# A change to a kernel

A Trainium2 kernel in raw Bass. Each change is traced through the code before it is run; then its result is given, and at the end why.

## The inputs

From the reference program:

~~~python
kernel_name = 'mk_macaron_d4_jaxref_r8_4f9ed2'
~~~

The reference program's inputs, by name, type and shape:

~~~text
L0_attn_x: float32 [4, 256, 256]
L0_attn_w_qkv: float32 [256, 768]
L0_attn_w_out: float32 [256, 256]
L0_attn_ln_scale: float32 [16]
L0_attn_ln_bias: float32 [16]
L0_ffn_lut: float32 [16]
L0_ffn_gate_idx: int32 [688, 256]
L0_ffn_up_idx: int32 [688, 256]
L0_ffn_down_idx: int32 [256, 688]
L1_attn_freqs: float32 [256, 32, 2]
L1_attn_wq_w: float32 [2048, 256]
L1_attn_wq_b: float32 [2048]
L1_attn_wkv_a_w: float32 [64, 256]
L1_attn_wkv_b_w: float32 [4096, 64]
L1_attn_norm_w: float32 [64]
L1_attn_out_w: float32 [256, 2048]
L1_attn_out_b: float32 [256]
L1_ffn_W_router: float32 [256, 8]
L1_ffn_We_gate: float32 [8, 256, 176]
L1_ffn_We_up: float32 [8, 256, 176]
L1_ffn_We_down: float32 [8, 176, 256]
L1_ffn_Ws_gate: float32 [256, 352]
L1_ffn_Ws_up: float32 [256, 352]
L1_ffn_Ws_down: float32 [352, 256]
L2_attn_Wq: float32 [256, 2048]
L2_attn_Wk: float32 [256, 2048]
L2_attn_Wv: float32 [256, 2048]
L2_attn_Wa: float32 [256, 16]
L2_attn_ba: float32 [16]
L2_attn_Wb: float32 [256, 16]
L2_attn_bb: float32 [16]
L2_attn_Wg: float32 [256, 2048]
L2_attn_Wo: float32 [2048, 256]
L2_attn_qcw: float32 [2048, 4]
L2_attn_qcb: float32 [2048]
L2_attn_kcw: float32 [2048, 4]
L2_attn_kcb: float32 [2048]
L2_attn_vcw: float32 [2048, 4]
L2_attn_vcb: float32 [2048]
L2_attn_ln_w: float32 [128]
L2_attn_ln_b: float32 [128]
L2_ffn_gate_w: float32 [64, 256]
L2_ffn_gate_up_proj: float32 [64, 256, 192]
L2_ffn_down_proj: float32 [64, 96, 256]
L2_ffn_shared_gate_w: float32 [192, 256]
L2_ffn_shared_up_w: float32 [192, 256]
L2_ffn_shared_down_w: float32 [256, 192]
L3_attn_wq: float32 [256, 256]
L3_attn_wk: float32 [256, 64]
L3_attn_wv: float32 [256, 64]
L3_attn_wo: float32 [256, 256]
L3_attn_wiq: float32 [256, 16]
L3_attn_wik: float32 [256, 16]
L3_attn_cwa: float32 [16]
L3_attn_cwb: float32 [16]
L3_ffn_w_up_q: int32 [1024, 256]
L3_ffn_w_up_scale: float32 [1024, 4]
L3_ffn_b_up: float32 [1024]
L3_ffn_w_up_lora_a: float32 [256, 16]
L3_ffn_w_up_lora_b: float32 [16, 1024]
L3_ffn_w_down_q: int32 [256, 1024]
L3_ffn_w_down_scale: float32 [256, 16]
L3_ffn_b_down: float32 [256]
L3_ffn_w_down_lora_a: float32 [1024, 16]
L3_ffn_w_down_lora_b: float32 [16, 256]
~~~

## The kernel

This version passes the check below. Parts that the changes do not touch are left out, as marked.

~~~python
import math
from contextlib import ExitStack
import concourse.bass as bass
from concourse import mybir
ALU = mybir.AluOpType
ACT = mybir.ActivationFunctionType
F32 = mybir.dt.float32
I32 = mybir.dt.int32
BF16 = mybir.dt.bfloat16
AX_X = mybir.AxisListType.X
AX_XY = mybir.AxisListType.XY
P = 128
# ... lines 13 to 15 left out
KC = D // P
HALF = 512
# ... lines 18 to 34 left out
    def sem(self, name):
        s = self.nc.alloc_semaphore(f"{self.name}_{name}_{self.seen}")
        self.sems.append(s)
        return s
# ... lines 39 to 52 left out
        self.xnT = sb("xnT", [P, KC, TOKENS])
# ... lines 54 to 56 left out
        self.before = sb("before", [P, P])
        self.upto = sb("upto", [P, P])
        self.after = sb("after", [P, P])
# ... lines 60 to 82 left out
        filled = st.sem("filled")
# ... lines 84 to 111 left out
def norm_stage(nc, core, kept=None, prefetch=None, x_loaded=None):
# ... lines 113 to 253 left out
def l0_decode_ffn_stage(nc, core, name, w, lut, in_idx, out_idx, idle=None):
# ... lines 255 to 440 left out
HEAD = 16
# ... lines 442 to 530 left out
def turn_stage(nc, core, name, src, chunks, dst, affine=None):
# ... lines 532 to 594 left out
def l0_head_norm_stage(nc, core, qk, wt, folded):
    PER = 2
    STEPS = TILES // PER
    ROWS = PER * 2 * HEADS
    with Stage(nc, "head_norm") as st:
# ... lines 600 to 611 left out
        scaled = st.sem("scaled")
# ... lines 613 to 639 left out
        def _(pe):
# ... lines 641 to 655 left out
            for g in range(4):
                for i in range(2):
                    p = 2 * g + i
                    for c in range(KC):
                        for e in range(2):
                            h = 2 * p + e
                            at = (i * KC + c) * P + e * LATENT
# ... lines 663 to 722 left out
def l0_attention(nc, core, held, head_rows, affine, wt, folded):
    WIDE = 32
    GROUP = P // HEAD
    ROWS = P // WIDE
    with ExitStack() as ctx:
# ... lines 728 to 737 left out
        with Stage(nc, "l0_heads") as st:
# ... lines 739 to 761 left out
            PAIRS = BATCH * HEADS // 2
# ... lines 763 to 823 left out
            def _(act):
                def take(m):
                    act.wait_ge(summed, m + 1)
                    if m >= 2:
                        act.wait_ge(turned, m - 1)
                    act.copy(raw[m % 2][:], ps_o[:, 0:SEQ]).then_inc(raw_ready, 1)
# ... lines 830 to 839 left out
            def _(dve):
                def normalise(m):
# ... lines 842 to 848 left out
                    at = ROWS * HEAD * group
                    dst = o[:, 2 * b:2 * b + 2, at:at + ROWS * HEAD].rearrange("p t (j d) -> p t j d", j=ROWS)
                    for t in range(2):
                        last = dve.tensor_tensor(dst[:, t], sums[:, t, :, 0:HEAD],
# ... lines 853 to 902 left out
def l1_experts_stage(nc, core, name, t, xn, rows, results, held, idle):
    E = EXPERTS1
# ... lines 905 to 910 left out
    with Stage(nc, name) as st:
# ... lines 912 to 920 left out
        nth = st.sb("nth", [P, TILES, E])
# ... lines 922 to 959 left out
        w_loaded = st.sem("w_loaded")
# ... lines 961 to 1041 left out
        def _(pe):
# ... lines 1043 to 1051 left out
            def shared_out_of(n):
# ... lines 1053 to 1055 left out
                for r in range(2):
                    at = slice((2 * n + r) * P, (2 * n + r + 1) * P)
# ... lines 1058 to 1122 left out
            pe.wait_ge(w_loaded, 32)
# ... lines 1124 to 1135 left out
        def _(act):
            act.activation(spare[:], core.half_col[:], ACT.Exp).then_inc(table_ready, 1)
            for i in range(0, TILES, TILES // 2):
                act.copy(xn_second[:, i:i + TILES // 2, 0:D], xn[:, i:i + TILES // 2, 0:D]).then_inc(copied, 1)
# ... lines 1140 to 1160 left out
        def _(dve):
# ... lines 1162 to 1216 left out
            for s in range(SHARED):
                h, u = s // UNITS1, s % UNITS1
                at = slice(h * HALF, (h + 1) * HALF)
# ... lines 1220 to 1240 left out
            def take_x(i):
                dve.wait_ge(x_turned, i + 1)
                if i >= 2:
                    dve.wait_ge(up_filled, i - 1)
                dve.tensor_copy(xsT[i % 2][:], bank_x[i % 2][:, 0:KC * P].rearrange("p (c s) -> p c s", c=KC))\
                    .then_inc(x_ready, 1)
                if i % CHUNK == 0:
                    chunk = chunks[i // CHUNK]
                    at = slice(chunk.start, chunk.stop)
                    dve.tensor_scalar(put_at[:, at], xs[:, at, D], NOWHERE, None, ALU.add).then_inc(put_ready, 1)
# ... lines 1251 to 1274 left out
LATENT = 64
# ... lines 1276 to 1310 left out
def l1_latent_stage(nc, core, wt, lat, latT):
    with Stage(nc, "latent") as st:
# ... lines 1313 to 1362 left out
        def _(dve):
# ... lines 1364 to 1373 left out
            for e in range(2):
                last = dve.tensor_tensor(lat[:, :, e, :], plain[:], gain, ALU.mult)
            last.then_inc(lat_ready, 1)
# ... lines 1377 to 1390 left out
def wide_project_stage(nc, core, name, oT, project, early, heads, l3):
    w_up, w_down, up_q, up_scale, up_a, up_b, down_q, down_scale, down_a, down_b = l3
    with Stage(nc, name) as st:
        late = [st.sb(f"w{i}", [P, 4, KC, DH2]) for i in range(2)]
# ... lines 1395 to 1413 left out
        scaled = st.sem("scaled")
        block = st.block()
        per = project.per
        G = P // BLOCK3
        @block.sync
        def _(sp):
# ... lines 1420 to 1424 left out
            for c in range(KC):
                for j in range(G):
                    sp.dma_start(s_up[j * BLOCK3:(j + 1) * BLOCK3, c, :],
                                 up_scale[G * c + j].partition_broadcast(BLOCK3)).then_inc(up_loaded, 16)
# ... lines 1429 to 1434 left out
        def _(pe):
# ... lines 1436 to 1441 left out
            for half in range(2):
                some = range(half * heads // 2, (half + 1) * heads // 2)
                for i in (2 * half, 2 * half + 1):
                    pe.wait_ge(project.loaded[i], 16)
# ... lines 1446 to 1463 left out
        def _(dve):
# ... lines 1465 to 1469 left out
            dve.wait_ge(up_loaded, 16 * (1 + KC * G))
            dve.scalar_tensor_tensor(out=w_up[:], in0=q_up[:], scalar=-7.5, in1=s_up[:],
                                     op0=ALU.add, op1=ALU.mult).then_inc(scaled, 1)
            dve.wait_ge(down_loaded, 16 * (1 + G))
            dve.scalar_tensor_tensor(out=w_down[:], in0=q_down[:], scalar=-7.5, in1=s_down[:],
                                     op0=ALU.add, op1=ALU.mult).then_inc(scaled, 1)
            add(range(TILES // 2))
            dve.wait_ge(scaled, 1)
# ... lines 1478 to 1483 left out
            dve.wait_ge(scaled, 2)
# ... lines 1485 to 1517 left out
def l1_attention(nc, core, wt, b_out, idle):
    UNITS = PAIRS1 * BATCH
    with ExitStack() as ctx:
# ... lines 1521 to 1527 left out
        with Stage(nc, "l1_heads") as st:
# ... lines 1529 to 1572 left out
            def _(pe):
                def project(j):
                    if j > 0:
                        pe.wait_ge(q_ready, j)
                    for c in range(KC):
                        mm = pe.matmul(ps_q[:], q_fold[:, j // 2, c, :],
                                       core.xnT[:, c, (j % 2) * HALF:(j % 2 + 1) * HALF],
                                       start=(c == 0), stop=(c == KC - 1))
                    mm.then_inc(q_done, 1)
# ... lines 1582 to 1611 left out
                def turn_o(n):
                    pe.wait_ge(o_ready, n + 1)
                    for q in range(2):
                        tr = pe.transpose(ps_o[n % 2][:, 1, q * P:(q + 1) * P],
                                          o[n % 2][:, q].rearrange("p e n -> p (e n)"), core.ident[:])
                    tr.then_inc(o_turned, 1)
# ... lines 1618 to 1632 left out
            def _(act):
# ... lines 1634 to 1640 left out
                def exps(m):
# ... lines 1642 to 1647 left out
                    for j, (lo, hi) in enumerate(PARTS):
                        at = 2 * j + m % 2
                        act.activation(e[m % 4][:, lo:hi], logit[m % 4][:, lo:hi], ACT.Exp,
                                       bias=shift[:, m % 4, j:j + 1], scale=-1.0,
                                       accum_out=total[:, n % 4, at:at + 1]).then_inc(exp_done, 1)
                def take_o(n):
                    p, b = n // BATCH, n % BATCH
                    act.wait_ge(o_turned, n + 1)
                    act.copy(oT[:, p, b * SEQ:(b + 1) * SEQ], ps_o[n % 2][:, 1, :]).then_inc(o_copied, 1)
# ... lines 1657 to 1712 left out
LOG_BEFORE, LOG_UPTO, B, NEG_B, NEG_BG, TO_END, FROM_START = range(7)
COLUMNS = 7
def l2_decay_stage(nc, core, weights, bias, table, rows_out):
    with Stage(nc, "decay") as st:
# ... lines 1717 to 1732 left out
        z_ready = st.sem("z_ready")
# ... lines 1734 to 1766 left out
        def _(act):
            act.wait_ge(z_ready, 1)
# ... lines 1769 to 1779 left out
        def _(dve):
# ... lines 1781 to 1784 left out
            dve.tensor_tensor(z[:], ps[:], row[:].unsqueeze(1).broadcast_to([P, TILES, 2 * HEADS2]), ALU.add)\
                .then_inc(z_ready, 1)
            dve.wait_ge(z_ready, 1)
# ... lines 1788 to 1807 left out
LEVELS2 = 4
def l2_fill_counts():
    order = {f"p{half}": [] for half in range(2)}
    order.update({f"b{c}{i}": [] for c in range(2) for i in range(3)})
    for h in range(-1, HEADS2):
        p, more = h + 1, h + 1 < HEADS2
# ... lines 1814 to 1820 stand in the diff
            order[f"p{half}"] += [("o", h - 1)] if h >= 1 else []
            order[f"p{half}"] += [("v", p), ("g", p)] if more else []
        if more:
            order["b11"] += [("kk", p)]
            order["b10"] += [("kk", p)]
        if h >= 0:
            order["b01"] += [("u", h)]
            order["b02"] += [("state", h)]
# ... lines 1829 to 1837 stand in the diff
    for half in range(2):
        order[f"p{half}"] += [("o", HEADS2 - 1)]
    return {(bank, what, h): n + 1 for bank, uses in order.items() for n, (what, h) in enumerate(uses)}
def l2_heads_stage(nc, core, w_heads, conv_heads, table, rows, ln_w, ln_b, oT, w, spare, project):
    LEVELS = LEVELS2
    BK = P // 4
    WIDE = P // 2
    TOP, LOW = slice(0, WIDE), slice(WIDE, P)
    BLOCKS = [slice(q * BK, (q + 1) * BK) for q in range(P // BK)]
    B0, B1, B2, B3 = BLOCKS
    PAIR = 2 * P + BK
    SY = BATCH
# ... lines 1850 to 1856 stand in the diff
        conv = [st.sb(f"conv{b}", [P, 3, TAPS + 1]) for b in range(2)]
        row = st.sb("row", [P, BATCH, CHUNKS2, P])
        gain = st.sb("gain", [P, 1])
        offset = st.sb("offset", [P, 1])
        log_scale = st.sb("log_scale", [P, 1])
# ... lines 1862 to 1869 left out
        first_of = [st.sb(f"first{c}", [P, 2 * PAIR + 2 * P]) for c in range(2)]
        mz = [st.sb(f"mz{c}", [P, SY, 2, BK]) for c in range(2)]
        mt = [st.sb(f"mt{c}", [P, SY, BK]) for c in range(2)]
# ... lines 1873 to 1875 left out
        Y = [st.sb(f"y{c}", [P, SY, P]) for c in range(2)]
        qk = [st.sb(f"qk{c}", [P, SY, P]) for c in range(2)]
        bv = [st.sb(f"bv{c}", [P, SY, DH2]) for c in range(2)]
# ... lines 1879 to 1889 left out
        ps_p = [st.ps(f"ps_p{i}", [P, HALF]) for i in range(2)]
        bank = [[st.ps(f"bank{c}{i}", [P, SY, P]) for i in range(3)] for c in range(2)]
        tile_of_bank = {f"b{c}{i}": bank[c][i] for c in range(2) for i in range(3)}
# ... lines 1893 to 1895 left out
        w_loaded = [st.sem(f"w_loaded{b}") for b in range(2)]
        row_loaded = st.sem("row_loaded")
        filled = {x: st.sem(f"filled_{x}") for x in ("p0", "p1", "b00", "b01", "b02", "b10", "b11", "b12")}
        read = {x: st.sem(f"read_{x}") for x in ("p0", "p1", "b00", "b01", "b02", "b10", "b11", "b12")}
        conv_step = st.sem("conv_step")
        feat_ready = [st.sem(f"feat_ready{i}") for i in range(3)]
        gate_ready = st.sem("gate_ready")
# ... lines 1903 to 1909 stand in the diff
        rstd_ready = st.sem("rstd_ready")
        eps_added = st.sem("eps_added")
        on_ready = st.sem("on_ready")
        shaped_ready = st.sem("shaped_ready")
        gated = st.sem("gated")
# ... lines 1915 to 1919 left out
        def m_first(c, s):
            at = s // 2 * PAIR + s % 2 * P
            return first_of[c][:, at:at + P]
        def first_and_eye(c, s, q):
            at, eye_at = s // 2 * PAIR + s % 2 * P + q.start, s // 2 * PAIR + 2 * P
            both = first_of[c][q, at:2 * eye_at - at].rearrange("p (a n) -> p a n", a=2)
            return both[:, :, 0:BK]
        eye = first_of[0][:, 2 * P:PAIR]
# ... lines 1928 to 1936 left out
        def _(sp):
            sp.dma_start(gain[:], ln_w.rearrange("(d a) -> d a", a=1)).then_inc(rows_loaded, 16)
            sp.dma_start(offset[:], ln_b.rearrange("(d a) -> d a", a=1)).then_inc(rows_loaded, 16)
            def load_weights(p):
# ... lines 1941 to 1944 left out
                sp.dma_start(conv[b][:], conv_heads[p]).then_inc(w_loaded[b], 16)
                sp.dma_start(w[b][:], w_heads[p]).then_inc(w_loaded[b], 16)
# ... lines 1947 to 1960 left out
            for b in range(2):
                sp.wait_ge(filled["p1"], nth["p1", "g", HEADS2 - 2 + b])
                project.load(sp, b, w[b])
        @block.tensor
        def _(pe):
            def begin(name, what, h):
# ... lines 1967 to 2021 stand in the diff
                        mm = pe.matmul(bank[c][0][above, s, 0:BK], m_first(c, s)[below, above], Y[c][below, s, below],
                                       start=True, stop=True)
# ... lines 2024 to 2029 stand in the diff
                        pe.matmul(bank[c][1][q, s, 0:BK], z[c][q, s, 0:BK], w32[c][q, s, :], start=True, stop=True)
                    mm = pe.matmul(bank[c][1][B1, s, 0:BK], w32[c][B0, s, :], z[c][B0, s, 0:BK], start=True, stop=True)
                mm.then_inc(filled[f"b{c}1"], 1)
            def outer_w(c, h):
                pe.wait_ge(low_ready[c], h + 1)
                begin(f"b{c}0", "w64", h)
                for s in S:
                    mm = pe.matmul(bank[c][0][TOP, s, 0:WIDE], m_first(c, s)[LOW, TOP], Y[c][LOW, s, LOW],
                                   start=True, stop=True)
                mm.then_inc(filled[f"b{c}0"], 1)
            def corner(c, h):
# ... lines 2041 to 2045 left out
            def query_key(c, h):
                if c == 0:
                    pe.wait_ge(feat_ready[Q], h + 1)
                begin(f"b{c}2", "qk", h)
                for s in S:
                    mm = pe.matmul(bank[c][2][:, s, :], cols(feat[K][h % 2], c, s), cols(feat[Q][h % 2], c, s),
                                   start=True, stop=True)
                mm.then_inc(filled[f"b{c}2"], 1)
            def turn(name, what, h, source):
                begin(name, what, h)
                for s in S:
# ... lines 2057 to 2063 stand in the diff
                turn("b02", "k_end", h, lambda s: cols(feat[K][h % 2], 0, s))
            def key_key(c, p):
                if c == 0:
                    pe.wait_ge(feat_ready[K], p + 1)
                begin(KK_BANK[c], "kk", p)
                for s in S:
# ... lines 2070 to 2083 stand in the diff
                for j in range(4):
                    tr = pe.transpose(ps_p[half][:, j * P:(j + 1) * P], on[:, 4 * half + j, :], core.ident[:])
                tr.then_inc(filled[f"p{half}"], 1)
            def multiply(name, what, h, lhsT, rhs):
                begin(name, what, h)
                for s in S:
                    mm = pe.matmul(tile_of_bank[name][:, s, :], lhsT(s), rhs(s), start=True, stop=True)
                mm.then_inc(filled[name], 1)
            for which, what in ((K, "k"), (Q, "q"), (V, "v"), (G, "g")):
                for half in range(2):
                    project(0, which, what, half)
# ... lines 2095 to 2121 stand in the diff
                    turn_o(h - 1, 0)
                if more:
# ... lines 2124 to 2145 stand in the diff
                if more:
                    key_key(1, p)
                pe.wait_ge(read["b01"], nth["b01", "u", h])
                multiply("b02", "state", h, lambda s: k_end[:, s, :], lambda s: u[0][:, s, :])
                multiply("b00", "o", h, lambda s: qk[0][:, s, :], lambda s: u[0][:, s, :])
                pe.wait_ge(read["b02"], nth["b02", "state", h])
# ... lines 2152 to 2166 stand in the diff
        def _(act):
            def take(p, which, what, half):
                b = p % 2
                if p >= 1:
                    act.wait_ge(feat_ready[which], p)
                act.wait_ge(filled[f"p{half}"], nth[f"p{half}", what, p])
                src = ps_p[half][:].rearrange("p (s n) -> p s n", n=SEQ)
                act.copy(padded[which][:, 2 * half:2 * half + 2, PAD:], src)
                act.activation(taps[which][:, 2 * half:2 * half + 2, :], src, ACT.Identity,
                               bias=conv[b][:, which, TAPS:TAPS + 1],
                               scale=conv[b][:, which, TAPS - 1:TAPS]).then_inc(read[f"p{half}"], 1)
            def silu(p, which):
                act.wait_ge(conv_step, conv_count(p, which, TAPS - 2))
                if which == V:
                    if p >= 1:
                        act.wait_ge(filled["b12"], nth["b12", "v", p - 1])
                elif p >= 2:
                    act.wait_ge(filled["b12"], nth["b12", "qs", p - 2])
                act.activation(feat[which][p % 2][:], taps[which][:].rearrange("p s n -> p (s n)"), ACT.Silu)\
                    .then_inc(feat_ready[which], 1)
            def take_gate(p, half):
# ... lines 2188 to 2190 left out
                act.activation(gate[p % 2][:, half * HALF:(half + 1) * HALF], ps_p[half][:], ACT.Tanh, scale=0.5)\
                    .then_inc(read[f"p{half}"], 1)
            def exps(p, which):
                for c in range(2):
                    act.wait_ge(cut_ready[which], 2 * p + c + 1)
                    m = (e1, e2)[which][c]
                    if which == 0:
# ... lines 2198 to 2224 stand in the diff
                act.copy(Y[c][B2, :, B3], bank[c][1][B2, :, 0:BK]).then_inc(low_ready[c], 1)
                act.copy(z[c][B1, :, 0:BK], bank[c][1][B1, :, 0:BK])
                act.copy(Y[c][B0, :, B1], bank[c][1][B0, :, 0:BK]).then_inc(read[name], 1)
            def take_corner(c, h):
                name = f"b{c}1"
                act.wait_ge(filled[name], nth[name, "corner", h])
                act.copy(Y[c][TOP, :, LOW], bank[c][1][TOP, :, 0:WIDE]).then_inc(read[name], 1)
            def scaled(name, what, h, dst, c, column):
                act.wait_ge(filled[name], nth[name, what, h])
                for s in S:
                    last = act.activation(dst[:, s, :], tile_of_bank[name][:, s, :], ACT.Copy,
                                          scale=columns(h, column, c)[:, s:s + 1])
                last.then_inc(read[name], 1)
            def whole(name, what, h, dst):
                act.wait_ge(filled[name], nth[name, what, h])
                act.copy(flat(dst[:]), flat(tile_of_bank[name][:])).then_inc(read[name], 1)
# ... lines 2241 to 2247 left out
            act.wait_ge(w_loaded[0], 32)
            for which, what in ((K, "k"), (Q, "q"), (V, "v")):
                for half in range(2):
                    take(0, which, what, half)
            exps(0, 0)
            exps(0, 1)
            silu(0, K)
            silu(0, Q)
            silu(0, V)
# ... lines 2257 to 2317 stand in the diff
        @block.vector
        def _(dve):
            WHAT = {K: "k", Q: "q", V: "v"}
            def convolve(p, which, j):
                if j == 0:
                    for half in range(2):
                        dve.wait_ge(read[f"p{half}"], nth[f"p{half}", WHAT[which], p])
                else:
                    dve.wait_ge(conv_step, conv_count(p, which, j - 1))
                dve.scalar_tensor_tensor(out=taps[which][:], in0=padded[which][:, :, j:j + SEQ],
                                         scalar=conv[p % 2][:, which, j:j + 1], in1=taps[which][:],
                                         op0=ALU.mult, op1=ALU.add).then_inc(conv_step, 1)
            def first(c, p):
                name = KK_BANK[c]
                dve.wait_ge(e_ready[0], 2 * p + c + 1)
                dve.wait_ge(filled[name], nth[name, "kk", p])
                if p >= 1:
                    dve.wait_ge(filled[f"b{c}0"], nth[f"b{c}0", "w64", p - 1])
                for s in S:
                    last = dve.scalar_tensor_tensor(out=m_first(c, s), in0=tile_of_bank[name][:, s, :],
# ... lines 2338 to 2352 stand in the diff
                    before = mz[c][:, :, 1, :]
                dve.tensor_tensor(mz[c][:, :, 1, :], bank[c][0][:, :, BK:2 * BK], before, ALU.add)\
                    .then_inc(read[name], 1)
# ... lines 2356 to 2364 stand in the diff
                if what == "w32":
                    dve.tensor_copy(w32[c][:], bank[c][0][:, :, 0:BK]).then_inc(read[name], 1)
                else:
                    dve.tensor_copy(w64[c], bank[c][0][TOP, :, 0:WIDE]).then_inc(read[name], 1)
            def query_key(c, h):
# ... lines 2370 to 2374 left out
            def moments(h):
                dve.wait_ge(read["b12"], nth["b12", "o", h])
                for t in range(TILES):
                    last = dve.bn_stats(stats[:, t, :], o[:, t, :])
                last.then_inc(stats_ready, 1)
                dve.wait_ge(stats_ready, h + 1)
                for t in range(TILES):
                    last = dve.bn_aggr(mean_var[:, t, :], stats[:, t, :])
                last.then_inc(mean_ready, 1)
            def normalise(h, some):
# ... lines 2385 to 2387 left out
                for t in some:
                    last = dve.tensor_scalar(on[:, t, :], o[:, t, :], mean_var[:, t, 0:1], rstd[:, t:t + 1],
                                             ALU.subtract, ALU.mult)
                last.then_inc(on_ready, 1)
# ... lines 2392 to 2400 left out
            for q in BLOCKS:
                for c in range(2):
                    for pair in range(2):
                        at = pair * PAIR + 2 * P
                        last = dve.tensor_copy(first_of[c][q, at:at + BK], core.ident[q, q])
                last.then_inc(constants_ready, 1)
            dve.wait_ge(constants_ready, 13)
            for which in CONV_ORDER:
                for j in range(TAPS - 1):
# ... lines 2410 to 2452 stand in the diff
                    convolve(p, Q, 1)
                dve.wait_ge(filled["b10"], nth["b10", "ks", h])
                dve.wait_ge(read["b12"], nth["b12", "v", h])
                for s in S:
                    last = dve.scalar_tensor_tensor(out=r[:, s, :], in0=bank[1][0][:, s, :],
                                                    scalar=columns(h, NEG_BG, 1)[:, s:s + 1],
                                                    in1=bv[1][:, s, :], op0=ALU.mult, op1=ALU.add)
                last.then_inc(read["b10"], 1)
                if more:
                    convolve(p, Q, 2)
                    convolve(p, V, 0)
# ... lines 2464 to 2471 stand in the diff
            gate_o(HEADS2 - 1)
        @block.gpsimd
        def _(pool):
            def gaps(p, which):
                pool.wait_ge(row_loaded, 16 * (p + 1))
                for c in range(2):
                    m = (e1, e2)[which][c]
                    if p >= 1 and which == 0:
                        pool.wait_ge(read[KK_BANK[c]], nth[KK_BANK[c], "kk", p - 1])
# ... lines 2481 to 2502 left out
            for c in range(2):
                pool.memset(Y[c][:], 0.0).then_inc(constants_ready, 1)
# ... lines 2505 to 2514 left out
def l2_attention(nc, core, rows, w_gates, b_gates, w_heads, conv_heads, ln_w, ln_b, w_out, l3):
    with ExitStack() as ctx:
        oT = ctx.enter_context(nc.sbuf_tensor("l2a_oT", [P, HEADS2, TOKENS], F32))
        w = [ctx.enter_context(nc.sbuf_tensor(f"l2a_w{b}", [P, 4, KC, DH2], F32)) for b in range(2)]
        project = WideProject(nc, w_out)
# ... lines 2520 to 2523 left out
def l2_experts_stage(nc, core, name, t, xn, results, cleared, held):
    E, S = EXPERTS2, CAPACITY2
    EG = HALF // S
    GROUPS = E // EG
    PAIRS = EG // 2
    SETS = 3
# ... lines 2530 to 2533 left out
    with Stage(nc, name) as st:
# ... lines 2535 to 2555 left out
        nth = st.sb("nth", [P, GROUPS, PAIRS])
# ... lines 2557 to 2580 left out
        ROWS = P // PAIRS
# ... lines 2582 to 2586 left out
        w_loaded = [st.sem(f"w_loaded{b}") for b in range(SETS)]
# ... lines 2588 to 2623 left out
        diagonal_ready = st.sem("diagonal_ready")
# ... lines 2625 to 2631 left out
        def _(sp):
            def load_in(g):
                sp.dma_start(w_in[g % SETS][:], t["l2_in_w"][g]).then_inc(w_loaded[g % SETS], 16)
            def load_out(g):
                sp.dma_start(w_out[g % SETS][:], t["l2_out_w"][g]).then_inc(w_loaded[g % SETS], 16)
# ... lines 2637 to 2653 left out
        def _(pool):
            pool.memset(logit[:, :, E:], LARGEST).then_inc(padded, 1)
            pool.memset(keep[:], 1.0).then_inc(const_step, 1)
            pool.iota(number[:], pattern=[[1, S]], base=1, channel_multiplier=0).then_inc(const_step, 1)
# ... lines 2658 to 2664 left out
            def take(g, pairs=range(PAIRS)):
                b = g % 2
                if g >= 2:
                    pool.wait_ge(x_filled, g - 1)
                for q in pairs:
                    pool.wait_ge(take_ready, q + 1 if g == 0 else count_of(g))
                    pool.indirect_dma_start(
                        xg[b][:, q, :], None, t["l2_xn_rows"][:, :],
                        bass.IndirectOffsetOnAxis(take_at[:, g, q:q + 1], 0)).then_inc(x_loaded[b], 16)
# ... lines 2674 to 2690 left out
        def _(pe):
# ... lines 2692 to 2700 left out
            def shared_out_of(n):
# ... lines 2702 to 2706 left out
                for r in range(2):
                    at = slice((2 * n + r) * P, (2 * n + r + 1) * P)
# ... lines 2709 to 2744 left out
            def up(g):
                b = g % 2
                pe.wait_ge(w_loaded[g % SETS], 32 * (g // SETS + 1))
# ... lines 2748 to 2820 left out
            pe.wait_ge(diagonal_ready, len(BY_PE) * TOP2)
# ... lines 2822 to 2828 left out
        def _(act):
# ... lines 2830 to 2834 left out
            for s in range(UNITS):
                h, u = s // SHARED2, s % SHARED2
                at = slice(h * HALF, (h + 1) * HALF)
                banks = shared_banks[s % 2]
                act.wait_ge(shared_filled, 2 * s + 1)
                act.activation(shared_hidden[:, u, at], banks[0][0:F2, :], ACT.Silu).then_inc(shared_taken, 1)
                act.wait_ge(shared_filled, 2 * s + 2)
                act.copy(shared_up[:, u, at], banks[1][0:F2, :]).then_inc(shared_taken, 1)
            def take_x(g):
                act.wait_ge(x_filled, g + 1)
                if g >= 2:
                    act.wait_ge(up_filled, 2 * (g - 1))
                for c in range(KC):
                    act.copy(xgT[g % 2][:, c, :], bank_x[c][:]).then_inc(x_read, 1)
            take_x(0)
            for g in range(GROUPS):
# ... lines 2851 to 2859 left out
                act.copy(hiddenT[b][:], bank_r[0:F2, :]).then_inc(h_ready, 1)
# ... lines 2861 to 2864 left out
                for i in range(2):
                    act.wait_ge(e_filled, 2 * g + i + 1)
                    act.copy(eo[b][:, 2 * i:2 * i + 2, :], bank_e[i][:]).then_inc(eo_ready, 1)
            act.wait_ge(weights_ready, 1)
            for n, i in enumerate(BY_PE):
                for k in range(TOP2):
                    act.activation(diagonal[:, n, k, :], core.ident[:], ACT.Copy, scale=weight[:, i, k:k + 1])\
                        .then_inc(diagonal_ready, 1)
        @block.vector
        def _(dve):
# ... lines 2875 to 2880 left out
            def one_hot(g, q):
# ... lines 2882 to 2885 left out
                for i in range(0, TILES, TILES // pieces):
                    some = slice(i, i + TILES // pieces)
# ... lines 2888 to 2891 left out
            def locate(g, pairs=slice(0, PAIRS)):
                mine = found[g % 2]
                if g == 0:
                    dve.wait_ge(i_filled, pairs.stop)
# ... lines 2896 to 2904 left out
                dve.tensor_tensor(mine[:, pairs], from_index, own[:, pairs], ALU.mult).then_inc(found_ready, 1)
                dve.wait_ge(found_ready, pairs.stop if g == 0 else PAIRS + g)
# ... lines 2907 to 2992 left out
            for s in range(UNITS):
                h, u = s // SHARED2, s % SHARED2
                at = slice(h * HALF, (h + 1) * HALF)
# ... lines 2996 to 3017 left out
def l1_ffn(nc, core, name, t, n, idle=None):
# ... lines 3019 to 3021 left out
        norm_stage(nc, core, xn, prefetch=held.load)
# ... lines 3023 to 3027 left out
        norm_stage(nc, core, xn, prefetch=held.load)
# ... lines 3029 to 3038 left out
def l3_ffn_stage(nc, core, name, w_up, w_down, b_up, b_down, idle=None, out=None):
# ... lines 3040 to 3109 left out
def l3_attention(nc, core, held, head_rows, window, pool_w):
    SCALE = 1.0 / float(HEAD) ** 0.5
    GROUP = P // HEAD
    with ExitStack() as ctx:
# ... lines 3114 to 3121 left out
        with Stage(nc, "l3_heads") as st:
# ... lines 3123 to 3133 left out
            both = st.sb("both", [P, TILES, 2, KV3])
# ... lines 3135 to 3167 left out
            z_ready = st.sem("z_ready")
# ... lines 3169 to 3197 left out
            def _(pe):
# ... lines 3199 to 3221 left out
                def scores(t):
                    pe.wait_ge(packed_ready, t // 2 + 1)
                    if t >= 2:
                        pe.wait_ge(z_ready, t - 1)
# ... lines 3226 to 3357 left out
        core = Core(nc, ctx)
# ... lines 3359 to 3496 left out
~~~

## The check

Each version is built for the chip and then run in the instruction-level simulator with its race detector on. The run must end, and the outputs must be finite and agree with the reference within bounds. A version can fail by a data race, a semaphore race, a deadlock, NaN or inf, wrong values, a read of memory that it has not written, or a refusal by the build. The simulator fills memory that was never written with NaN and refuses most reads of bytes that still belong to an earlier tile.

## Change 1, to the kernel above

~~~diff
--- before.py
+++ after.py
@@ -1814,7 +1814,7 @@
         if h >= 0:
             for c in range(2):
                 order[f"b{c}0"] += [(f"m{n}", h) for n in range(1, LEVELS2 + 1)] + [("z", h), ("w32", h), ("w64", h)]
-                order[f"b{c}1"] += [(f"mt{n}", h) for n in range(1, LEVELS2 + 1)] + [("zT", h), ("x", h), ("corner", h)]
+                order[f"b{c}1"] += [("x", h), ("corner", h)]
                 order[f"b{c}2"] += [("qk", h)] + ([("k_end", h)] if c == 0 else []) + [("v", h)]
         for half in range(2):
             order[f"p{half}"] += [("k", p), ("q", p)] if more else []
@@ -1829,9 +1829,6 @@
             order["b00"] += [("o", h)]
             order["b10"] += [("ks", h)]
             order["b12"] += [("qs", h)]
-        if more:
-            order["b01"] += [("mT", p)]
-            order["b02"] += [("mT", p)]
         if h >= 0:
             order["b11"] += [("u", h)]
             order["b12"] += [("o", h)]
@@ -1850,7 +1847,7 @@
     S = range(SY)
     PAD = TAPS - 1
     Q, K, V, G = range(4)
-    KK_BANK, MT_BANK, U_BANK = ("b11", "b10"), ("b02", "b01"), ("b01", "b11")
+    KK_BANK = ("b11", "b10")
     DONE_BEFORE = -1e30
     nth = l2_fill_counts()
     with Stage(nc, "l2_heads") as st:
@@ -1903,7 +1900,10 @@
         gap_ready = st.sem("gap_ready")
         cut_ready = [st.sem(f"cut_ready{i}") for i in range(2)]
         e_ready = [st.sem(f"e_ready{i}") for i in range(2)]
-        inner_ready = [st.sem(f"inner_ready{c}") for c in range(2)]
+        first_turned = [st.sem(f"first_turned{c}") for c in range(2)]
+        power_kept = [st.sem(f"power_kept{c}") for c in range(2)]
+        diagonal_ready = [st.sem(f"diagonal_ready{c}") for c in range(2)]
+        z_ready = [st.sem(f"z_ready{c}") for c in range(2)]
         low_ready = [st.sem(f"low_ready{c}") for c in range(2)]
         mean_ready = st.sem("mean_ready")
         stats_ready = st.sem("stats_ready")
@@ -1967,55 +1967,39 @@
                 n = nth[name, what, h]
                 if n > 1:
                     pe.wait_ge(read[name], n - 1)
+            def project_from(p, which, what, half, c):
+                b = p % 2
+                if which == K and half == 0 and c == 0:
+                    pe.wait_ge(w_loaded[b], 32 * (p // 2 + 1))
+                if c == 0:
+                    begin(f"p{half}", what, p)
+                mm = pe.matmul(ps_p[half][:], w[b][:, which, c, :], core.xnT[:, c, half * HALF:(half + 1) * HALF],
+                               start=(c == 0), stop=(c == KC - 1))
+                if c == KC - 1:
+                    mm.then_inc(filled[f"p{half}"], 1)
             def project(p, which, what, half):
-                b = p % 2
-                if which == K and half == 0:
-                    pe.wait_ge(w_loaded[b], 32 * (p // 2 + 1))
-                begin(f"p{half}", what, p)
                 for c in range(KC):
-                    mm = pe.matmul(ps_p[half][:], w[b][:, which, c, :], core.xnT[:, c, half * HALF:(half + 1) * HALF],
-                                   start=(c == 0), stop=(c == KC - 1))
-                mm.then_inc(filled[f"p{half}"], 1)
+                    project_from(p, which, what, half, c)
             def level(n, c, h):
                 if n == 1:
-                    pe.wait_ge(read[MT_BANK[c]], nth[MT_BANK[c], "mT", h])
+                    pe.wait_ge(first_turned[c], h + 1)
                 else:
                     pe.wait_ge(read[f"b{c}0"], nth[f"b{c}0", f"m{n - 1}", h])
-                    pe.wait_ge(read[f"b{c}1"], nth[f"b{c}1", f"mt{n - 1}", h])
+                    pe.wait_ge(power_kept[c], (LEVELS - 1) * h + n - 1)
                 begin(f"b{c}0", f"m{n}", h)
                 for s in S:
-                    if n == 1:
-                        for q in BLOCKS:
-                            mm = pe.matmul(bank[c][0][q, s, 0:2 * BK], mt[c][q, s, :], first_and_eye(c, s, q),
-                                           start=True, stop=True)
-                    elif n < LEVELS:
-                        for q in BLOCKS:
-                            mm = pe.matmul(bank[c][0][q, s, 0:2 * BK], mt[c][q, s, :],
-                                           mz[c][q, s].rearrange("p a n -> p (a n)"), start=True, stop=True)
-                    else:
-                        for q in BLOCKS:
-                            mm = pe.matmul(bank[c][0][q, s, BK:2 * BK], mt[c][q, s, :], mz[c][q, s, 1, :],
-                                           start=True, stop=True)
+                    for q in BLOCKS:
+                        moving = first_and_eye(c, s, q) if n == 1 else mz[c][q, s].rearrange("p a n -> p (a n)")
+                        mm = pe.matmul(bank[c][0][q, s, 0:2 * BK], mt[c][q, s, :], moving, start=True, stop=True)
                 mm.then_inc(filled[f"b{c}0"], 1)
-                begin(f"b{c}1", f"mt{n}", h)
+            def last_update(c, h):
+                pe.wait_ge(read[f"b{c}0"], nth[f"b{c}0", f"m{LEVELS}", h])
                 for s in S:
                     for q in BLOCKS:
-                        mm = pe.matmul(bank[c][1][q, s, 0:BK], m_first(c, s)[q, q] if n == 1 else mz[c][q, s, 0, :],
-                                       mt[c][q, s, :], start=True, stop=True)
-                mm.then_inc(filled[f"b{c}1"], 1)
-            def last_update(c, h):
-                pe.wait_ge(read[f"b{c}0"], nth[f"b{c}0", f"m{LEVELS}", h])
-                pe.wait_ge(read[f"b{c}1"], nth[f"b{c}1", f"mt{LEVELS}", h])
-                for s in S:
-                    for q in BLOCKS:
-                        mm = pe.matmul(bank[c][1][q, s, 0:BK], mz[c][q, s, 1, :], mt[c][q, s, :], start=True, stop=True)
-                mm.then_inc(filled[f"b{c}1"], 1)
-                for s in S:
-                    for q in (B0, B1, B2):
                         mm = pe.matmul(bank[c][0][q, s, 0:BK], mt[c][q, s, :], mz[c][q, s, 1, :], start=True, stop=True)
                 mm.then_inc(filled[f"b{c}0"], 1)
             def inner_w(c, h):
-                pe.wait_ge(inner_ready[c], h + 1)
+                pe.wait_ge(diagonal_ready[c], 2 * h + 1)
                 begin(f"b{c}0", "w32", h)
                 for s in S:
                     for above, below in ((B0, B1), (B2, B3)):
@@ -2024,6 +2008,7 @@
                 mm.then_inc(filled[f"b{c}0"], 1)
             def inner_x(c, h):
                 pe.wait_ge(read[f"b{c}0"], nth[f"b{c}0", "w32", h])
+                pe.wait_ge(z_ready[c], h + 1)
                 begin(f"b{c}1", "x", h)
                 for s in S:
                     for q in (B0, B2):
@@ -2057,7 +2042,7 @@
                     tr = pe.transpose(tile_of_bank[name][:, s, :], source(s), core.ident[:])
                 tr.then_inc(filled[name], 1)
             def turn_values(c, h):
-                if c == 0:
+                if c == 1:
                     pe.wait_ge(feat_ready[V], h + 1)
                 turn(f"b{c}2", "v", h, lambda s: cols(feat[V][0], c, s))
             def turn_keys(h):
@@ -2070,14 +2055,6 @@
                     k = cols(feat[K][p % 2], c, s)
                     mm = pe.matmul(tile_of_bank[KK_BANK[c]][:, s, :], k, k, start=True, stop=True)
                 mm.then_inc(filled[KK_BANK[c]], 1)
-            def turn_first(c, p):
-                pe.wait_ge(read[KK_BANK[c]], nth[KK_BANK[c], "kk", p])
-                begin(MT_BANK[c], "mT", p)
-                for s in S:
-                    for q in BLOCKS:
-                        mm = pe.matmul(tile_of_bank[MT_BANK[c]][q, s, 0:BK], m_first(c, s)[q, q], eye[q, :],
-                                       start=True, stop=True)
-                mm.then_inc(filled[MT_BANK[c]], 1)
             def turn_o(h, half):
                 pe.wait_ge(on_ready, 2 * h + half + 1)
                 begin(f"p{half}", "o", h)
@@ -2095,27 +2072,27 @@
             pe.wait_ge(constants_ready, 13)
             for c in range(2):
                 key_key(c, 0)
-                turn_first(c, 0)
+            level(1, 0, 0)
+            level(1, 1, 0)
             for h in range(HEADS2):
                 p, more = h + 1, h + 1 < HEADS2
-                level(1, 0, h)
-                level(1, 1, h)
                 query_key(0, h)
                 query_key(1, h)
                 level(2, 0, h)
                 level(2, 1, h)
                 if more:
                     project(p, K, "k", 0)
-                    project(p, K, "k", 1)
+                turn_keys(h)
                 level(3, 0, h)
                 level(3, 1, h)
-                turn_keys(h)
+                if more:
+                    project(p, K, "k", 1)
+                turn_values(1, h)
+                level(4, 0, h)
+                level(4, 1, h)
                 if more:
                     project(p, Q, "q", 0)
-                level(4, 0, h)
-                level(4, 1, h)
                 turn_values(0, h)
-                turn_values(1, h)
                 last_update(0, h)
                 last_update(1, h)
                 if h >= 1:
@@ -2124,22 +2101,24 @@
                     project(p, Q, "q", 1)
                 inner_w(0, h)
                 inner_w(1, h)
-                if h >= 1:
-                    turn_o(h - 1, 1)
                 if more:
                     project(p, V, "v", 0)
                 inner_x(0, h)
                 inner_x(1, h)
+                if h >= 1:
+                    turn_o(h - 1, 1)
                 if more:
-                    project(p, V, "v", 1)
+                    project(p, G, "g", 0)
                 outer_w(0, h)
                 outer_w(1, h)
                 if more:
-                    project(p, G, "g", 0)
+                    project_from(p, V, "v", 1, 0)
                 corner(0, h)
                 corner(1, h)
                 if more:
+                    project_from(p, V, "v", 1, 1)
                     key_key(0, p)
+                pe.wait_ge(diagonal_ready[0], 2 * h + 2)
                 pe.wait_ge(read["b01"], nth["b01", "corner", h])
                 pe.wait_ge(read["b02"], nth["b02", "v", h])
                 multiply("b01", "u", h, lambda s: Y[0][:, s, :], lambda s: bv[0][:, s, :])
@@ -2152,15 +2131,18 @@
                 multiply("b10", "ks", h, lambda s: cols(feat[K][h % 2], 1, s), lambda s: state[:, s, :])
                 multiply("b12", "qs", h, lambda s: cols(feat[Q][h % 2], 1, s), lambda s: state[:, s, :])
                 if more:
-                    project(p, G, "g", 1)
+                    project_from(p, G, "g", 1, 0)
                 pe.wait_ge(read["b10"], nth["b10", "ks", h])
+                pe.wait_ge(diagonal_ready[1], 2 * h + 2)
                 pe.wait_ge(read["b11"], nth["b11", "corner", h])
                 multiply("b11", "u", h, lambda s: Y[1][:, s, :], lambda s: r[:, s, :])
                 if more:
-                    turn_first(0, p)
-                    turn_first(1, p)
+                    project_from(p, G, "g", 1, 1)
+                    level(1, 0, p)
                 pe.wait_ge(read["b11"], nth["b11", "u", h])
                 multiply("b12", "o", h, lambda s: qk[1][:, s, :], lambda s: u[1][:, s, :])
+                if more:
+                    level(1, 1, p)
             turn_o(HEADS2 - 1, 0)
             turn_o(HEADS2 - 1, 1)
         @block.scalar
@@ -2198,27 +2180,15 @@
                         act.activation(flat(m[:]), flat(m[:]), ACT.Exp).then_inc(e_ready[0], 1)
                     else:
                         act.activation(flat(m[:]), flat(m[:]), ACT.Exp, bias=log_scale[:]).then_inc(e_ready[1], 1)
-            def take_first(c, p):
-                name = MT_BANK[c]
-                act.wait_ge(filled[name], nth[name, "mT", p])
-                if p >= 1:
-                    act.wait_ge(filled[f"b{c}1"], nth[f"b{c}1", "x", p - 1])
-                act.copy(mt[c][:], tile_of_bank[name][:, :, 0:BK]).then_inc(read[name], 1)
-            def take_level(n, c, h):
-                name = f"b{c}1"
-                act.wait_ge(filled[name], nth[name, f"mt{n}", h])
-                act.copy(mt[c][:], bank[c][1][:, :, 0:BK]).then_inc(read[name], 1)
-            def take_inverse(c, h):
-                name = f"b{c}1"
-                act.wait_ge(filled[name], nth[name, "zT", h])
-                if h >= 1:
-                    act.wait_ge(filled[U_BANK[c]], nth[U_BANK[c], "u", h - 1])
-                for q in (B1, B3):
-                    last = act.copy(Y[c][q, :, q], bank[c][1][q, :, 0:BK])
-                last.then_inc(inner_ready[c], 1)
-                for q in (B2, B0):
-                    last = act.copy(Y[c][q, :, q], bank[c][1][q, :, 0:BK])
-                last.then_inc(read[name], 1)
+            def keep_power(n, c, h):
+                name = f"b{c}0"
+                act.wait_ge(filled[name], nth[name, f"m{n}", h])
+                act.copy(mz[c][:, :, 0, :], bank[c][0][:, :, 0:BK]).then_inc(power_kept[c], 1)
+            def keep_z(c, h):
+                act.wait_ge(read[f"b{c}0"], nth[f"b{c}0", "z", h])
+                for q, at in ((B0, 0), (B2, 0), (B1, BK)):
+                    last = act.copy(z[c][q, :, at:at + BK], mz[c][q, :, 1, :])
+                last.then_inc(z_ready[c], 1)
             def take_x(c, h):
                 name = f"b{c}1"
                 act.wait_ge(filled[name], nth[name, "x", h])
@@ -2257,61 +2227,57 @@
             for half in range(2):
                 take_gate(0, half)
             act.wait_ge(affine_ready, 2)
-            for c in range(2):
-                take_first(c, 0)
             for h in range(HEADS2):
                 p, more = h + 1, h + 1 < HEADS2
-                take_level(1, 0, h)
-                take_level(1, 1, h)
+                keep_power(1, 0, h)
+                keep_power(1, 1, h)
                 if more:
                     exps(p, 0)
-                take_level(2, 0, h)
-                take_level(2, 1, h)
+                keep_power(2, 0, h)
+                keep_power(2, 1, h)
                 if more:
                     exps(p, 1)
-                    act.wait_ge(w_loaded[p % 2], 32 * (p // 2 + 1))
-                    take(p, K, "k", 0)
-                    take(p, K, "k", 1)
-                take_level(3, 0, h)
-                take_level(3, 1, h)
                 if h >= 1:
                     silu(h, V)
+                keep_power(3, 0, h)
+                keep_power(3, 1, h)
                 if h >= 1:
                     act.wait_ge(read["b12"], nth["b12", "o", h - 1])
                 scaled("b02", "k_end", h, k_end, 0, TO_END)
                 if more:
-                    take(p, Q, "q", 0)
+                    act.wait_ge(w_loaded[p % 2], 32 * (p // 2 + 1))
+                    take(p, K, "k", 0)
+                    take(p, K, "k", 1)
                 if h >= 1:
                     act.wait_ge(filled["b11"], nth["b11", "u", h - 1])
+                scaled("b12", "v", h, bv[1], 1, B)
+                if more:
+                    take(p, Q, "q", 0)
                 scaled("b02", "v", h, bv[0], 0, B)
-                take_inverse(0, h)
-                take_inverse(1, h)
-                scaled("b12", "v", h, bv[1], 1, B)
+                keep_z(0, h)
+                keep_z(1, h)
                 if h >= 1:
                     shape_o(h - 1, 0)
                 if more:
                     take(p, Q, "q", 1)
+                    take(p, V, "v", 0)
+                take_x(0, h)
+                take_x(1, h)
                 if h >= 1:
                     shape_o(h - 1, 1)
                 if more:
-                    take(p, V, "v", 0)
-                take_x(0, h)
-                take_x(1, h)
-                if more:
                     silu(p, K)
-                    take(p, V, "v", 1)
                     take_gate(p, 0)
                 take_corner(0, h)
                 take_corner(1, h)
+                if more:
+                    take(p, V, "v", 1)
                 whole("b01", "u", h, u[0])
                 whole("b02", "state", h, state)
                 scaled("b12", "qs", h, o_state, 1, FROM_START)
+                whole("b11", "u", h, u[1])
                 if more:
                     take_gate(p, 1)
-                whole("b11", "u", h, u[1])
-                if more:
-                    take_first(0, p)
-                    take_first(1, p)
                     silu(p, Q)
             for half in range(2):
                 shape_o(HEADS2 - 1, half)
@@ -2338,15 +2304,18 @@
                                                     scalar=columns(p, NEG_B, c)[:, s:s + 1],
                                                     in1=e1[c][:, s, :], op0=ALU.mult, op1=ALU.mult)
                 last.then_inc(read[name], 1)
+            def turn_first(c, p):
+                dve.wait_ge(read[KK_BANK[c]], nth[KK_BANK[c], "kk", p])
+                pairs = first_of[c][:, 0:2 * PAIR].rearrange("p (a n) -> p a n", n=PAIR)[:, :, 0:2 * P]
+                each = pairs.rearrange("p a (b n) -> p a b n", n=P)
+                for q in BLOCKS:
+                    last = dve.transpose(mt[c][q].rearrange("p (a b) n -> p a b n", b=2), each[q, :, :, q])
+                last.then_inc(first_turned[c], 1)
             eyes = eye.unsqueeze(1).broadcast_to([P, SY, BK])
             def level(n, c, h):
                 name = f"b{c}0"
                 dve.wait_ge(filled[name], nth[name, f"m{n}", h])
-                dve.wait_ge(filled[f"b{c}1"], nth[f"b{c}1", f"mt{n}", h])
-                if n < LEVELS:
-                    dve.tensor_copy(mz[c][:, :, 0, :], bank[c][0][:, :, 0:BK])
-                else:
-                    dve.tensor_tensor(mt[c][:], bank[c][1][:, :, 0:BK], eyes, ALU.add).then_inc(read[f"b{c}1"], 1)
+                dve.transpose(mt[c][:], bank[c][0][:, :, 0:BK])
                 before = eyes
                 if n > 1:
                     dve.wait_ge(read[name], nth[name, f"m{n - 1}", h])
@@ -2356,9 +2325,15 @@
             def last_update(c, h):
                 name = f"b{c}0"
                 dve.wait_ge(filled[name], nth[name, "z", h])
-                for q, at in ((B0, 0), (B2, 0), (B1, BK)):
-                    last = dve.tensor_copy(z[c][q, :, at:at + BK], bank[c][0][q, :, 0:BK])
-                last.then_inc(read[name], 1)
+                dve.wait_ge(read[name], nth[name, f"m{LEVELS}", h])
+                dve.tensor_tensor(mz[c][:, :, 1, :], bank[c][0][:, :, 0:BK], mz[c][:, :, 1, :], ALU.add)\
+                    .then_inc(read[name], 1)
+            def turn_z(c, h):
+                dve.wait_ge(read[f"b{c}0"], nth[f"b{c}0", "z", h])
+                for some in ((B1, B3), (B2, B0)):
+                    for q in some:
+                        last = dve.transpose(Y[c][q, :, q], mz[c][q, :, 1, :])
+                    last.then_inc(diagonal_ready[c], 1)
             def take_w(what, c, h):
                 name = f"b{c}0"
                 dve.wait_ge(filled[name], nth[name, what, h])
@@ -2410,43 +2385,49 @@
                     convolve(0, which, j)
             for c in range(2):
                 first(c, 0)
+                turn_first(c, 0)
             for h in range(HEADS2):
                 p, more, late = h + 1, h + 1 < HEADS2, h >= 1
                 level(1, 0, h)
                 level(1, 1, h)
+                if late:
+                    convolve(h, V, 1)
                 query_key(0, h)
                 query_key(1, h)
                 level(2, 0, h)
                 level(2, 1, h)
                 if late:
+                    convolve(h, V, 2)
                     moments(h - 1)
-                    convolve(h, V, 2)
                 level(3, 0, h)
                 level(3, 1, h)
                 if late:
                     normalise(h - 1, range(TILES // 2))
+                level(4, 0, h)
+                level(4, 1, h)
                 if more:
                     convolve(p, K, 0)
-                level(4, 0, h)
-                level(4, 1, h)
                 last_update(0, h)
+                turn_z(0, h)
                 last_update(1, h)
+                turn_z(1, h)
                 if late:
                     normalise(h - 1, range(TILES // 2, TILES))
-                if more:
-                    convolve(p, K, 1)
                 take_w("w32", 0, h)
                 take_w("w32", 1, h)
                 if more:
+                    convolve(p, K, 1)
                     convolve(p, K, 2)
+                    convolve(p, Q, 0)
                 take_w("w64", 0, h)
                 take_w("w64", 1, h)
                 if late:
                     gate_o(h - 1)
                 if more:
-                    convolve(p, Q, 0)
                     first(0, p)
+                    turn_first(0, p)
                     first(1, p)
+                    turn_first(1, p)
                 dve.wait_ge(filled["b00"], nth["b00", "o", h])
                 dve.tensor_copy(tiles(o[:], 0), bank[0][0][:]).then_inc(read["b00"], 1)
                 if more:
@@ -2464,8 +2445,6 @@
                 dve.wait_ge(read["b12"], nth["b12", "qs", h])
                 dve.wait_ge(filled["b12"], nth["b12", "o", h])
                 dve.tensor_tensor(tiles(o[:], 1), bank[1][2][:], o_state[:], ALU.add).then_inc(read["b12"], 1)
-                if more:
-                    convolve(p, V, 1)
             moments(HEADS2 - 1)
             normalise(HEADS2 - 1, range(TILES // 2))
             normalise(HEADS2 - 1, range(TILES // 2, TILES))
~~~

### Trace

1. The diff, in order.
   - Fill order: b{c}1 keeps only `x`, `corner`, plus u and, for b11, kk. The `mT` fills leave b01/b02.
   - Semaphores: `inner_ready` goes. `first_turned`, `power_kept`, `diagonal_ready`, `z_ready` come, one each per c.
   - PE: `project` is split by c. `level` writes only b{c}0, columns 0:64, and `last_update` writes b{c}0 for all four blocks. `inner_w`/`inner_x` get new waits, the `turn_first` matmul goes, and the order changes.
   - ACT: `keep_power` (bank c0 to mz half 0) and `keep_z` (mz half 1 to z) replace `take_first`, `take_level`, `take_inverse`.
   - DVE: 32×32 transposes fill mt (from first_of, then from PSUM) and Y's diagonal. Convolutions move.

2. Does PE issue each bank in the order of `nth`? For h=0:
   - b10: kk0=1, m1..m4=2..5, z=6, w32=7, w64=8, kk1=9, ks=10, then m1 of head 1=11. PE issues `key_key(1,p)` before "ks" and `level(1,1,p)` after it.
   - b11: kk0, x, corner, kk1, u. PE matches.
   - b02: qk, k_end, v, state; b12: qk, v, qs, o. `turn_keys`, `turn_values(1)`, `turn_values(0)` match.
   - p1: k, q, o, v, g. `turn_o(h-1,1)` now follows `inner_x` but still precedes V half 1. p0 has G half 0 after V half 0.

   All counts agree.

3. Split projections: calls name c=0 and c=1, and the `c == KC - 1` line closes the group only if KC is 2. D stands in left-out lines. The split requires KC=2 and nothing printed contradicts it. Between the two halves PE writes only other banks, so the group's PSUM bits are undisturbed. The w reload and `project.load` key on p1 "g", still the last use of w[b], because G half 1 is issued last.

4. Is the algebra complete? Level 1: `mt` = Mᵀ, so the product is [M² | M] and Z=I+M. Level 2 gives M⁴ and Z up to M³. Level 3 gives M⁸ and Z up to M⁷. Level 4 now runs full width: M¹⁶ and Z up to M¹⁵. `last_update` adds M¹⁶Z into mz half 1, reaching M³¹, enough for a strictly triangular 32-block. Y's diagonal gets Zᵀ by `dve.transpose`, z gets Z. Both match the old destinations.

5. Are the transposes legal? The Trainium skill's VectorE page gives DVE transpose as independent 32×32 blocks. mt [128,4,32] from bank columns 0:32 is one block per quadrant and s. `turn_first` uses [32,2,2,32] views, with s=2a+b matching `s // 2 * PAIR + s % 2 * P`. Destinations are fp32 SBUF and inputs start in the output's own quadrant. Nothing is refused by a printed rule.

6. Level handshake, head h. `power_kept` rises three times per head, and level n waits for 3h+n-1: h=0,n=2 needs 1; n=4 needs 3; h=1,n=2 needs 4. Could PE overwrite bank c0 while ACT still reads it? Level 2 waits on both `read` (m1) and `power_kept` (1), so both readers are done. After level 4 only DVE reads, and PE `last_update` waits for `read` m4. DVE increments `read` on the add after the transpose, and the queue is FIFO, so mt is there as well.

7. Overwrites of mt and mz. `turn_first(c,p)` follows `first`, which waits for filled "w64" of head h; `inner_x`, the last reader of mt (as `w32`), precedes w64 on PE, and matmuls complete in order. `level(1)` of the next head overwrites mz half 1: has ACT's `keep_z` read it? PE `inner_x` waits `z_ready[c] >= h + 1` before it can reach `level(1,c,p)`, and DVE waits for that fill. Closed.

8. Y was written behind a wait on u(h-1); that wait went with `take_inverse`. `turn_z` waits for `read` z of h, hence for a PE fill issued after both u matmuls of h-1. Safe. `outer_w` reads Y[LOW, LOW], including B2's diagonal, yet apart from `begin` it waits only on `low_ready`, an ACT signal. Is DVE's second pair covered? `inner_x` waited for `read` w32, and `take_w("w32")` sits after both `turn_z` calls on DVE. Covered, and u waits for 2h+2 as well.

9. The convolution sequence on the shared `conv_step` remains K0,K1,K2,Q0,Q1,Q2,V0,V1,V2; V1 merely moves to the next trip under `late`, so the counts hold. bv[1] is now written before bv[0], but the b11 "u" wait of h-1 stands above both, so r's read is finished. The feat_ready[V] wait moved to c==1, which PE now issues first.

10. Deadlock search, middle trip h=1, p=2. PE G half 0 precedes `outer_w` and needs ACT's take of V half 0, which stands before `take_x`. `take_x` needs `inner_x`, issued earlier. DVE Q0 needs ACT's Q half 1, whose `shape_o(h-1,0)` predecessor needs `normalise` first half, after level 3. `turn_o(h-1,1)` needs `normalise` second half, before w32. DVE `first(1,p)` needs `key_key(1,p)`, which waits only for ACT corner and v and earlier DVE steps. The tail waits `b00` o, ks, u, o follow in one direction. On the last trip the `more` branches drop consistently; on the first, `level(1,·,0)` stands before the loop. No cycle appears.

11. Bank sharing. On filled m{n}, n=1..3, ACT `act.copy(mz[c][:, :, 0, :], bank[c][0][:, :, 0:BK])` and DVE `dve.transpose(mt[c][:], bank[c][0][:, :, 0:BK])` start from the same signal and read one bank on the same quadrants. Nothing orders them. The Trainium skill's PSUM page says two engines on one bank × quadrant collide, reads against reads included. No data hazard exists: both are reads, and every write is ordered against both (step 6). Whether the race detector counts two reads as a bank conflict is not settled by the printed lines. This stays the one open risk.

12. Weighing: counts, handshakes, algebra and overwrites all close. The riskiest new access is ACT's and DVE's joint read of bank c0, closed against every write by PE's waits on `read` together with `pe.wait_ge(power_kept[c], (LEVELS - 1) * h + n - 1)`, open only as a read-read bank conflict. If the detector flags that, it comes first and on every schedule. The forecast is a narrow pass, with a bank conflict as the main alternative.

Verdict before the run: it passes the check (chance of passing: 59 in 100).

### Result

The version failed with a data race.

~~~text
PsumBankConflict: PSUM bank conflict (core 0): DVE READ(l2_heads_bank00_11386) and the earlier Activation READ(l2_heads_bank00_11386) both use PSUM bank 2, partitions 0-31, and nothing orders them: the earlier instruction is Activation instruction #578 and engine DVE is only synchronized with Activation instructions through #573.
Prior Instruction I-17556 : ACT TensorCopy wait:S[l2_heads_filled_b00_11386]>=1 out=[dt.float32@l2_heads_mz0_11386_set:[[256, 128], [64, 4], [1, 32]]] in=[dt.float32@l2_heads_bank00_11386_set:[[512, 128], [128, 4], [1, 32]]]  update:S[l2_heads_power_kept0_11386]++1
Current Instruction I-19360 : DVE StreamTranspose wait:S[l2_heads_filled_b00_11386]>=1 out=[dt.float32@l2_heads_mt0_11386_set:[[128, 128], [1, 128]]] in=[dt.float32@l2_heads_bank00_11386_set:[[512, 128], [128, 4], [1, 32]]] 
~~~

## Trying a fix

Step 11 found this. Activation #578, `keep_power`, and DVE's StreamTranspose in `level` both wait only for `filled_b00` at 1, then read bank 2, partitions 0-31; DVE is synchronized only through #573. DVE must wait for each `power_kept[c]` below `LEVELS`, on both c.

~~~diff
--- before.py
+++ after.py
@@ -2316,4 +2316,6 @@
                 name = f"b{c}0"
                 dve.wait_ge(filled[name], nth[name, f"m{n}", h])
+                if n < LEVELS:
+                    dve.wait_ge(power_kept[c], (LEVELS - 1) * h + n)
                 dve.transpose(mt[c][:], bank[c][0][:, :, 0:BK])
                 before = eyes
~~~

ACT makes three copies per head and c, so level n ends at count 3h+n, and DVE's transpose and add now follow it. The next copy needs PE's next fill, behind DVE's `read`. Level 4 has no ACT reader. The new risk is a cycle: ACT's `silu(h, V)` before copy 3 needs V2, which DVE issues before level 3, so none appears in printed lines. Left-out Pool waits and a fault hidden so far remain the danger. Chance of passing: 84 in 100.

The patched version passed the check.

The pass confirms that the wait on `power_kept[c]` closes the conflict in the simulator, with no second fault behind it; the patched version was not run on a chip. The patch cures the fault for both c. It puts DVE's transpose and add of levels 1 to 3 behind ACT's copy, and so also behind what ACT issues before that copy, such as `exps` and `silu(h, V)`; the rest of the change stays whole. PE's own `power_kept` wait now repeats order that `read` carries.

## Why change 1 failed

The deciding rule stands in the Trainium skill's PSUM page: two engines on one bank and quadrant at once conflict, reads against reads included. Before the change each fill of these banks had readers on one engine only: ACT's `take_level` read bank c1 while DVE's `level` read bank c0, and the level-4 fill of bank c1 was read by DVE alone.

On a chip this is harm when the reads overlap: that page measures ScalarE-read with VectorE-read raising `PSUM_COLLISION` (status 1004) and mostly wrong data. This kernel on a chip: not run.

The trace in hindsight. Step 11 found the exact pair, then went wrong at "No data hazard exists: both are reads". The PSUM page it cited says colliding reads return wrong data, so the read-read pair is itself the hazard. Step 12 then forecast a pass against a pair that step 11 had shown to be unordered.

Step 6 checked the two readers only against PE's next write, never against each other. Its order claim "DVE increments `read` on the add after the transpose, and the queue is FIFO, so mt is there as well" is not at fault: the patched version keeps the same transpose, add and `read` increment, with no other signal to PE for the transposes of m1 to m4 into mt, and passes.

To carry over. When a change gives one filled PSUM bank a second reader on another engine, check that where both touch the same quadrant some chain of waits orders one read after the other; a shared wait on the fill, and a later wait by PE on both, do not order the two reads.
